# Self-attention phase: order of the tensor engine's work within a head pair

A Trainium2 kernel in raw Bass, reviewed for correctness before it was run.

## The reference

~~~python
import numpy as np
import jax
import jax.numpy as jnp
def _softmax(x, axis=-1):
    return jax.nn.softmax(x, axis=axis)
def _gelu(x):
    return jax.nn.gelu(x, approximate=True)
def _silu(x):
    return jax.nn.silu(x)
def _sigmoid(x):
    return jax.nn.sigmoid(x)
def _layernorm(x, axis=-1, eps=1e-05):
    m = jnp.mean(x, axis=axis, keepdims=True)
    v = jnp.var(x, axis=axis, keepdims=True)
    return (x - m) / jnp.sqrt(v + eps)
def _scatter_add(tgt, idx, src, axis=0):
    return tgt.at[idx].add(src)
def _segment_sum(src, seg, n):
    return jax.ops.segment_sum(src, seg, n)
kernel_name = 'mk_decoder_postln_d1_seqx_r4_2c579a'
def setup_inputs(seed: int=0):
    np.random.seed(seed)
    _w = jnp.asarray
    def _rec_inputs():
        import jax
        import jax.numpy as jnp
        _rk = jax.random.key(seed)
        x = -0.0002928 + 1 * jax.random.normal(jax.random.fold_in(_rk, 1), (8, 512, 256), jnp.float32)
        _lenS = 512 - jax.random.randint(jax.random.fold_in(_rk, 7), (8,), 0, max(1, 512 // 4) + 1, jnp.int32)
        _lenS2 = 1024 - jax.random.randint(jax.random.fold_in(_rk, 8), (8,), 0, max(1, 1024 // 4) + 1, jnp.int32)
        _ctx_1024P = jax.random.normal(jax.random.fold_in(_rk, 11), (8, 16, 256), jnp.float32)
        _ctx_1024c = jax.random.dirichlet(jax.random.fold_in(_rk, 511), 0.3 * jnp.ones((16,), jnp.float32), (8, 1024))
        _ctx_1024t = jnp.einsum('bsk,bkd->bsd', _ctx_1024c, _ctx_1024P)
        _ctx_1024t = _ctx_1024t * jax.lax.rsqrt(jnp.mean(jnp.square(_ctx_1024t)) + 1e-12) * 0.953939
        ctx_1024 = -1.39393e-06 + 0.999914 * (_ctx_1024t + 0.3 * jax.random.normal(jax.random.fold_in(_rk, 611), (8, 1024, 256), jnp.float32))
        return (x, ctx_1024)
    x, ctx_1024 = _rec_inputs()
    def _L0_attn_setup():
        import jax, jax.numpy as jnp
        import numpy as np
        B, T, D = (1, 512, 256)
        H, S, LV = (16, 64, 12)
        HD = D // H
        NEG = -1e+30
        def _level_matrix(length, num_levels):
            t = np.arange(length)
            xor = t[:, None] ^ t[None, :]
            lv = np.zeros((length, length), dtype=np.int32)
            for k in range(num_levels - 1):
                lv += (xor >= 1 << k).astype(np.int32)
            return jnp.asarray(lv)
        def _forward(x, Wq, Wk, Wv, Wdl, Wdt, Wout, A_log, dt_bias, Lp, ln_g, ln_b):
            Bb, Tt, Dd = x.shape
            Q = (x @ Wq.T).reshape(Bb, Tt, H, S)
            K = (x @ Wk.T).reshape(Bb, Tt, H, S)
            V = (x @ Wv.T).reshape(Bb, Tt, H, HD)
            dl = (x @ Wdl.T).reshape(Bb, Tt, H, LV)
            A = -jnp.exp(A_log)
            dt = jax.nn.softplus(x @ Wdt.T + dt_bias)
            g = A[None, None, :] * dt
            Lam = jax.nn.softplus(Lp[None, None] * dl)
            cg = jnp.cumsum(g, axis=1)
            diff = cg[:, :, None, :] - cg[:, None, :, :]
            tri = np.tril(np.ones((Tt, Tt), dtype=bool))
            decay = jnp.exp(jnp.where(tri[None, :, :, None], diff, NEG))
            levels = _level_matrix(Tt, LV)
            lam_ts = jnp.take_along_axis(Lam[:, :, :, None, :], levels[None, :, None, :, None], axis=-1)[..., 0]
            scores = jnp.einsum('bthd,bshd->bhts', Q, K) * S ** (-0.5)
            Wmat = scores * jnp.transpose(decay, (0, 3, 1, 2)) * jnp.transpose(lam_ts, (0, 2, 1, 3))
            Y = jnp.einsum('bhts,bshd->bthd', Wmat, V).reshape(Bb, Tt, H * HD)
            o = Y @ Wout.T + x
            mu = o.mean(-1, keepdims=True)
            var = ((o - mu) ** 2).mean(-1, keepdims=True)
            return (o - mu) * jax.lax.rsqrt(var + 1e-05) * ln_g + ln_b
        ks = jax.random.split(jax.random.key(seed), 8)
        n = jax.random.normal
        w = 0.02
        return {'x': n(ks[0], (B, T, D), jnp.float32), 'Wq': n(ks[1], (H * S, D), jnp.float32) * w, 'Wk': n(ks[2], (H * S, D), jnp.float32) * w, 'Wv': n(ks[3], (H * HD, D), jnp.float32) * w, 'Wdl': n(ks[4], (H * LV, D), jnp.float32) * w, 'Wdt': n(ks[5], (H, D), jnp.float32) * w, 'Wout': n(ks[6], (D, H * HD), jnp.float32) * w, 'A_log': jnp.log(jnp.arange(1, H + 1, dtype=jnp.float32)), 'dt_bias': n(ks[7], (H,), jnp.float32), 'Lp': jnp.ones((H, LV), jnp.float32), 'ln_g': jnp.ones((D,), jnp.float32), 'ln_b': jnp.zeros((D,), jnp.float32)}
    _L0_attn_all = _L0_attn_setup()
    _L0_attn_in = {k: v for k, v in _L0_attn_all.items() if k in ('Wq', 'Wk', 'Wv', 'Wdl', 'Wdt', 'Wout', 'A_log', 'dt_bias', 'Lp', 'ln_g', 'ln_b')}
    del _L0_attn_all
    def _L0_xattn_setup():
        import jax, jax.numpy as jnp
        import numpy as np
        DIM = 256
        NUM_HEADS = 16
        HEAD_DIM = DIM // NUM_HEADS
        SCALE = HEAD_DIM ** (-0.5)
        key = jax.random.key(seed)
        ks = jax.random.split(key, 8)
        B, QL, KL = (2, 512, 512)
        s = DIM ** (-0.5)
        return {'q': jax.random.normal(ks[0], (B, QL, DIM), jnp.float32), 'k': jax.random.normal(ks[1], (B, KL, DIM), jnp.float32), 'v': jax.random.normal(ks[2], (B, KL, DIM), jnp.float32), 'Wq': jax.random.normal(ks[3], (DIM, DIM), jnp.float32) * s, 'Wk': jax.random.normal(ks[4], (DIM, DIM), jnp.float32) * s, 'Wv': jax.random.normal(ks[5], (DIM, DIM), jnp.float32) * s, 'Wo': jax.random.normal(ks[6], (DIM, DIM), jnp.float32) * s, 'bo': jax.random.normal(ks[7], (DIM,), jnp.float32) * 0.02}
    _L0_xattn_all = _L0_xattn_setup()
    _L0_xattn_in = {k: v for k, v in _L0_xattn_all.items() if k in ('Wq', 'Wk', 'Wv', 'Wo', 'bo')}
    del _L0_xattn_all
    def _L0_ffn_setup():
        import jax, jax.numpy as jnp
        import numpy as np
        B, S, D, E, H, K = (64, 512, 256, 32, 1024, 8)
        key = jax.random.key(seed)
        k0, k1, k2, k3 = jax.random.split(key, 4)
        x = jax.random.normal(k0, (B, S, D), jnp.float32)
        gate_w = jax.random.normal(k1, (E, D), jnp.float32) * (1.0 / np.sqrt(D))
        gate_b = jnp.zeros((E,), jnp.float32)
        w1 = jax.random.normal(k2, (E, D + 1, H), jnp.float32) * (1.0 / np.sqrt(D + 1))
        w2 = jax.random.normal(k3, (E, H + 1, D), jnp.float32) * (1.0 / np.sqrt(H + 1))
        return {'x': x, 'gate_w': gate_w, 'gate_b': gate_b, 'w1': w1, 'w2': w2}
    _L0_ffn_all = _L0_ffn_setup()
    _L0_ffn_in = {k: v for k, v in _L0_ffn_all.items() if k in ('gate_w', 'gate_b', 'w1', 'w2')}
    del _L0_ffn_all
    return {'x': x, 'ctx_1024': ctx_1024, 'L0_attn_Wq': _L0_attn_in['Wq'], 'L0_attn_Wk': _L0_attn_in['Wk'], 'L0_attn_Wv': _L0_attn_in['Wv'], 'L0_attn_Wdl': _L0_attn_in['Wdl'], 'L0_attn_Wdt': _L0_attn_in['Wdt'], 'L0_attn_Wout': _L0_attn_in['Wout'], 'L0_attn_A_log': _L0_attn_in['A_log'], 'L0_attn_dt_bias': _L0_attn_in['dt_bias'], 'L0_attn_Lp': _L0_attn_in['Lp'], 'L0_attn_ln_g': _L0_attn_in['ln_g'], 'L0_attn_ln_b': _L0_attn_in['ln_b'], 'L0_xattn_Wq': _L0_xattn_in['Wq'], 'L0_xattn_Wk': _L0_xattn_in['Wk'], 'L0_xattn_Wv': _L0_xattn_in['Wv'], 'L0_xattn_Wo': _L0_xattn_in['Wo'], 'L0_xattn_bo': _L0_xattn_in['bo'], 'L0_ffn_gate_w': _L0_ffn_in['gate_w'], 'L0_ffn_gate_b': _L0_ffn_in['gate_b'], 'L0_ffn_w1': _L0_ffn_in['w1'], 'L0_ffn_w2': _L0_ffn_in['w2']}
def reference(x, ctx_1024, L0_attn_Wq, L0_attn_Wk, L0_attn_Wv, L0_attn_Wdl, L0_attn_Wdt, L0_attn_Wout, L0_attn_A_log, L0_attn_dt_bias, L0_attn_Lp, L0_attn_ln_g, L0_attn_ln_b, L0_xattn_Wq, L0_xattn_Wk, L0_xattn_Wv, L0_xattn_Wo, L0_xattn_bo, L0_ffn_gate_w, L0_ffn_gate_b, L0_ffn_w1, L0_ffn_w2):
    import jax
    import jax.numpy as jnp
    def _L0_attn_ref(x, Wq, Wk, Wv, Wdl, Wdt, Wout, A_log, dt_bias, Lp, ln_g, ln_b):
        import jax, jax.numpy as jnp
        import numpy as np
        B, T, D = (1, 512, 256)
        H, S, LV = (16, 64, 12)
        HD = D // H
        NEG = -1e+30
        def _level_matrix(length, num_levels):
            t = np.arange(length)
            xor = t[:, None] ^ t[None, :]
            lv = np.zeros((length, length), dtype=np.int32)
            for k in range(num_levels - 1):
                lv += (xor >= 1 << k).astype(np.int32)
            return jnp.asarray(lv)
        def _forward(x, Wq, Wk, Wv, Wdl, Wdt, Wout, A_log, dt_bias, Lp, ln_g, ln_b):
            Bb, Tt, Dd = x.shape
            Q = (x @ Wq.T).reshape(Bb, Tt, H, S)
            K = (x @ Wk.T).reshape(Bb, Tt, H, S)
            V = (x @ Wv.T).reshape(Bb, Tt, H, HD)
            dl = (x @ Wdl.T).reshape(Bb, Tt, H, LV)
            A = -jnp.exp(A_log)
            dt = jax.nn.softplus(x @ Wdt.T + dt_bias)
            g = A[None, None, :] * dt
            Lam = jax.nn.softplus(Lp[None, None] * dl)
            cg = jnp.cumsum(g, axis=1)
            diff = cg[:, :, None, :] - cg[:, None, :, :]
            tri = np.tril(np.ones((Tt, Tt), dtype=bool))
            decay = jnp.exp(jnp.where(tri[None, :, :, None], diff, NEG))
            levels = _level_matrix(Tt, LV)
            lam_ts = jnp.take_along_axis(Lam[:, :, :, None, :], levels[None, :, None, :, None], axis=-1)[..., 0]
            scores = jnp.einsum('bthd,bshd->bhts', Q, K) * S ** (-0.5)
            Wmat = scores * jnp.transpose(decay, (0, 3, 1, 2)) * jnp.transpose(lam_ts, (0, 2, 1, 3))
            Y = jnp.einsum('bhts,bshd->bthd', Wmat, V).reshape(Bb, Tt, H * HD)
            o = Y @ Wout.T + x
            mu = o.mean(-1, keepdims=True)
            var = ((o - mu) ** 2).mean(-1, keepdims=True)
            return (o - mu) * jax.lax.rsqrt(var + 1e-05) * ln_g + ln_b
        return _forward(x, Wq, Wk, Wv, Wdl, Wdt, Wout, A_log, dt_bias, Lp, ln_g, ln_b)
    def _L0_xattn_ref(q, k, v, Wq, Wk, Wv, Wo, bo):
        import jax, jax.numpy as jnp
        import numpy as np
        DIM = 256
        NUM_HEADS = 16
        HEAD_DIM = DIM // NUM_HEADS
        SCALE = HEAD_DIM ** (-0.5)
        B, QL, _ = q.shape
        KL = k.shape[1]
        qh = (q @ Wq.T).reshape(B, QL, NUM_HEADS, HEAD_DIM)
        kh = (k @ Wk.T).reshape(B, KL, NUM_HEADS, HEAD_DIM)
        vh = (v @ Wv.T).reshape(B, KL, NUM_HEADS, HEAD_DIM)
        attn = jnp.einsum('bnhc,bmhc->bhnm', qh, kh) * SCALE
        attn = jax.nn.softmax(attn, axis=-1)
        out = jnp.einsum('bhnm,bmhc->bnhc', attn, vh).reshape(B, QL, DIM)
        return out @ Wo.T + bo
    def _L0_ffn_ref(x, gate_w, gate_b, w1, w2):
        import jax, jax.numpy as jnp
        import numpy as np
        B, S, D, E, H, K = (64, 512, 256, 32, 1024, 8)
        b, s, d = x.shape
        logits = jnp.einsum('bsd,ed->bse', x, gate_w) + gate_b
        probs = jax.nn.softmax(logits, axis=-2)
        vals_t, idx_t = jax.lax.top_k(probs.transpose(0, 2, 1), K)
        vals = vals_t.transpose(0, 2, 1)
        idx = idx_t.transpose(0, 2, 1)
        flat_idx = idx.reshape(b, K * E)
        tok = jnp.take_along_axis(x, flat_idx[:, :, None], axis=1)
        tok = tok.reshape(b, K, E, d)
        merged = jnp.einsum('bked,bke->bed', tok, vals)
        ones = jnp.ones(merged.shape[:-1] + (1,), merged.dtype)
        h = jnp.einsum('bei,eih->beh', jnp.concatenate([merged, ones], -1), w1)
        h = jax.nn.gelu(h, approximate=False)
        o = jnp.einsum('bej,ejo->beo', jnp.concatenate([h, ones], -1), w2)
        out_tok = jnp.einsum('beo,bke->bkeo', o, vals).reshape(b, K * E, d)
        out = jnp.zeros_like(x).at[jnp.arange(b)[:, None], flat_idx].add(out_tok)
        return out
    x = _layernorm(x + _L0_attn_ref(x, L0_attn_Wq, L0_attn_Wk, L0_attn_Wv, L0_attn_Wdl, L0_attn_Wdt, L0_attn_Wout, L0_attn_A_log, L0_attn_dt_bias, L0_attn_Lp, L0_attn_ln_g, L0_attn_ln_b), axis=-1)
    x = _layernorm(x + _L0_xattn_ref(x, ctx_1024, ctx_1024, L0_xattn_Wq, L0_xattn_Wk, L0_xattn_Wv, L0_xattn_Wo, L0_xattn_bo), axis=-1)
    x = _layernorm(x + _L0_ffn_ref(x, L0_ffn_gate_w, L0_ffn_gate_b, L0_ffn_w1, L0_ffn_w2), axis=-1)
    return x
_drawn_inputs = setup_inputs
def setup_inputs(seed=0):
    import zlib
    import numpy as np
    out = dict(_drawn_inputs(seed))
    spreads = {'L0_attn_Lp': (1.0, 0.6),
     'L0_attn_ln_g': (1.0, 0.2),
     'L0_attn_ln_b': (0.0, 0.1),
     'L0_ffn_gate_b': (0.0, 0.8)}
    factors = {'L0_attn_Wq': 8.0,
     'L0_attn_Wk': 8.0,
     'L0_attn_Wv': 8.0,
     'L0_attn_Wdl': 8.0,
     'L0_attn_Wdt': 8.0,
     'L0_attn_Wout': 8.0,
     'L0_attn_A_log': 8.0,
     'L0_attn_dt_bias': 8.0,
     'L0_xattn_bo': 3.165}
    for name, (base, spread) in spreads.items():
        noise = np.random.default_rng([zlib.crc32(name.encode()), seed]).standard_normal(out[name].shape)
        drawn = base * np.exp(spread * noise) if base else spread * noise
        out[name] = jnp.asarray(drawn.astype(out[name].dtype))
    for name, factor in factors.items():
        out[name] = (out[name] * factor).astype(out[name].dtype)
    return out
~~~

## The kernel before

This version passed the check below.

Parts that the change does not touch are left out, as marked.

~~~python
from contextlib import ExitStack
import numpy as np
import concourse.bass as bass
from concourse import mybir
F32 = mybir.dt.float32
BF16 = mybir.dt.bfloat16
ALU = mybir.AluOpType
ACT = mybir.ActivationFunctionType
AX_X = mybir.AxisListType.X
P = 128
B, T, D = 8, 512, 256
H, S, HD = 16, 64, 16
LV, NL = 12, 10
KV = 1024
E, F, TOP = 32, 1024, 8
G = T // P
KD = D // P
PAIRS = H // 2
BLK = 32
BANK = 512
EG = 4
GROUPS = E // EG
FC = F // P
WCOLS = EG * KD * F
assert WCOLS == EG * FC * D
EPS = 1e-5
NV = D + H * LV
BH = B * H
# ... lines 29 to 37 left out
NCONST = 16
# ... lines 39 to 66 left out
def prologue(nc, sh, dram):
    with ExitStack() as ctx:
        def sb(name, shape, dt=F32):
            return ctx.enter_context(nc.sbuf_tensor(name, shape, dt))
        def sem(name):
            return ctx.enter_context(nc.semaphore(name))
# ... lines 73 to 82 left out
        psD = ctx.enter_context(nc.psum_tensor("pro_ps", [P, BANK], F32))
        psT = ctx.enter_context(nc.psum_tensor("pro_psT", [P, 5, G, P], F32))
# ... lines 85 to 106 left out
        def _(pool):
            nc.gpsimd.memset(wdt[:], 0.0).then_inc(wz, 1)
            nc.gpsimd.memset(sh.ident[:], 1.0)
            nc.gpsimd.memset(sh.identb[:], 1.0).then_inc(ident0, 1)
            pool.wait_ge(ident0, 1)
            for t in (sh.ident, sh.identb):
                nc.gpsimd.affine_select(out=t[:], in_=t[:], compare_op=ALU.is_equal, fill=0.0, base=0,
                                        pattern=[[-1, P]], channel_multiplier=1).then_inc(ident_ok, 1)
# ... lines 115 to 117 left out
        def _(pe):
# ... lines 119 to 128 left out
            for n in range(5):
                src = cg[:] if n == 4 else dist[:, n, :]
                for g in range(G):
                    last = nc.tensor.transpose(psT[:, n, g, :], src[:, g * P:(g + 1) * P], sh.ident[:])
                last.then_inc(tr_done, 1)
        @block.vector
# ... lines 135 to 178 left out
SECTIONS = ("pro", "first", "mid", "last", "tail")
class Lane:
# ... lines 181 to 197 left out
    def position(self, sec, name):
        if name[0] == "before":
            return self.index["mid"][name[1:]] - self.per_batch
        return self.index[sec][name]
# ... lines 202 to 214 left out
def sa_jobs(section):
# ... lines 216 to 219 left out
    for i in range(PAIRS if now else 6):
        a += [(n, i) for n, lag in (("qk", 0), ("state", 2), ("ktok", 1), ("near", 2))
              if sa_pair(section, i, lag) is not None]
        v += [("nearT", i)] * (sa_pair(section, i, 3) is not None)
# ... lines 224 to 234 left out
ACT_SLOTS, DVE_SLOTS = 2, 4
SA_ACT = Lane({s: sa_jobs(s)[0] for s in SECTIONS}, ACT_SLOTS)
SA_DVE = Lane({s: sa_jobs(s)[1] for s in SECTIONS}, DVE_SLOTS)
SCALE = S ** -0.5
POLY = {4: (0, 3), 5: (3, 6), 6: (6, 9)}
def self_attention(nc, sh, dram):
    with ExitStack() as ctx:
        def sb(name, shape, dt=F32):
            return ctx.enter_context(nc.sbuf_tensor(name, shape, dt))
        def sem(name):
            return ctx.enter_context(nc.semaphore(name))
        wq, wk = sb("wq", [P, KD, H * S]), sb("wk", [P, KD, H * S])
        wvl, wo = sb("wvl", [P, KD, NV]), sb("wo", [P, KD, D])
        lp = sb("lp", [P, H * LV])
        lng, lnb = sb("lng", [P, D]), sb("lnb", [P, D])
        xt, xtv = sb("xt", [P, KD, T]), sb("xtv", [P, KD, T])
        VL = sb("VL", [P, G, NV])
        V = sb("V", [P, G, H, BLK])
        zl = sb("zl", [P, G, H, LV])
        ul = sb("ul", [P, G * H * LV])
        lam = sb("lam", [P, G, H, LV])
        LC = sb("LC", [P, 10])
        VPF = sb("VPF", [P, G, 8, H])
        VP = sb("VP", [P, 2, G, 8, 2 * HD])
        upper = sb("upper", [P, G, H, 4])
        CF = sb("CF", [P, 16, H])
        diff = sb("diff", [P, H, G, BLK])
        cgb = sb("cgb", [P, H, G])
        EA, EB = sb("EA", [P, H * G, 8]), sb("EB", [P, H * G, 16])
        BL = sb("BL", [P, 5, H * G])
        LF = sb("LF", [P, H, G, BLK])
        NEAR = sb("NEAR", [P, H, G, BLK])
        QK = sb("QK", [P, 4, 2 * T])
        KB = sb("KB", [P, 2, T // BLK, 2, BLK])
        Kt = sb("Kt", [P, T])
        Mst = sb("Mst", [P, 16, 2 * HD])
        Wn = sb("Wn", [P, 2, 2, G, BLK])
        WT = sb("WT", [P, 2, 2, G, P])
        nearT = sb("nearT", [P, 2, P])
        tmp = sb("tmp", [P, G, 4, 2 * HD])
        Y = sb("Y", [P, G, H * HD])
        YT = sb("YT", [P, KD, T])
        o, n1 = sb("o", [P, G, D]), sb("n1", [P, G, D])
        stats, mv = sb("stats", [P, G, 6]), sb("mv", [P, G, 2])
        rstd, shift = sb("rstd", [P, G, 1]), sb("shift", [P, G, 1])
        psA = ctx.enter_context(nc.psum_tensor("psA", [P, ACT_SLOTS, 2 * BANK], F32))
        psV = ctx.enter_context(nc.psum_tensor("psV", [P, DVE_SLOTS, BANK], F32))
        w_loaded, x_loaded, xv_loaded, zeroed = (
            sem("sa_w_loaded"), sem("sa_x_loaded"), sem("sa_xv_loaded"), sem("sa_zeroed"))
        act_full, act_evac = sem("sa_act_full"), sem("sa_act_evac")
        dve_full, dve_evac = sem("sa_dve_full"), sem("sa_dve_evac")
        z_ready, expz, poly_ready, lam_used = (
            sem("sa_z_ready"), sem("sa_expz"), sem("sa_poly_ready"), sem("sa_lam_used"))
        spread, diff_ready, decay_ready = sem("sa_spread"), sem("sa_diff_ready"), sem("sa_decay_ready")
        v_copied, vp_ready, wt_ready = sem("sa_v_copied"), sem("sa_vp_ready"), sem("sa_wt_ready")
        y_ready, var, rstd_ready, n1_ready = sem("sa_y_ready"), sem("sa_var"), sem("sa_rstd"), sem("sa_n1_ready")
        block = ctx.enter_context(nc.Block())
        coefficients = _log1p_coefficients()
        x_of = lambda b: dram["xT"][:, bass.ds(b * T, T)].rearrange("(k p) t -> p k t", p=P)
        @block.sync
        def _(sp):
            sp.dma_start(xtv[:], x_of(0)).then_inc(xv_loaded, 16)
            sp.dma_start(wvl[:, :, 0:D], dram["WvT"].rearrange("(k p) n -> p k n", p=P)).then_inc(w_loaded, 16)
            sp.dma_start(wvl[:, :, D:], dram["WdlT"].rearrange("(k p) n -> p k n", p=P)).then_inc(w_loaded, 16)
            for dst, src in ((lp, "Lp"), (lng, "ln_g"), (lnb, "ln_b")):
                sp.dma_start(dst[:], dram[src].broadcast_to([P, dst.shape[1]])).then_inc(w_loaded, 16)
            sp.dma_start(xt[:], x_of(0)).then_inc(x_loaded, 16)
            for dst, src in ((wq, "WqT"), (wk, "WkT"), (wo, "WoutT")):
                sp.dma_start(dst[:], dram[src].rearrange("(k p) n -> p k n", p=P)).then_inc(w_loaded, 16)
            def body(sec, b):
                now, prev, nxt = flags(sec)
                if now and nxt:
                    sp.wait_ge(act_full, SA_ACT.count(sec, b, ("qk", 0)))
                    sp.dma_start(xtv[:], x_of(b + 1)).then_inc(xv_loaded, 16)
                    sp.wait_ge(act_full, SA_ACT.count(sec, b, ("qk", PAIRS - 1)))
                    sp.dma_start(xt[:], x_of(b + 1)).then_inc(x_loaded, 16)
            sections(sp, body)
            sp.wait_ge(x_loaded, 16 * B)
        @block.tensor
        def _(pe):
            def body(sec, b):
                now, prev, nxt = flags(sec)
                def before(i, name):
                    return (name, i - 1) if i else ("before", name, PAIRS - 1)
                def take_a(name, after=None):
                    pe.wait_ge(act_evac, SA_ACT.latest(sec, b, (name, 0), (after, ACT_SLOTS)))
                    return psA[:, SA_ACT.slot(sec, name)]
                def take_v(name):
                    pe.wait_ge(dve_evac, SA_DVE.count(sec, b, name))
                    return psV[:, SA_DVE.slot(sec, name)]
                def evacuated_a(name):
                    pe.wait_ge(act_evac, SA_ACT.latest(sec, b, (name, ACT_SLOTS)))
                def project_values(bn):
                    for n in range(2):
                        out = take_a(("vl", n))
                        if n == 0:
                            pe.wait_ge(xv_loaded, bn * 16 + 16)
                        for g in range(2):
                            for k in range(KD):
                                last = nc.tensor.matmul(out[:, g * BANK:g * BANK + NV],
                                                        xtv[:, k, (2 * n + g) * P:(2 * n + g + 1) * P], wvl[:, k, :],
                                                        start=(k == 0), stop=(k == KD - 1))
                        last.then_inc(act_full, 1)
                def transpose_y(k):
                    out = take_a(("yT", k))
                    pe.wait_ge(y_ready, b * 2 + 1 if k == 0 else b * 2)
                    for g in range(G):
                        last = nc.tensor.transpose(out[:, g * P:(g + 1) * P], Y[:, g, k * P:(k + 1) * P], sh.ident[:])
                    last.then_inc(act_full, 1)
                if sec == "pro":
                    pe.wait_ge(w_loaded, 16 * 8)
                    pe.wait_ge(zeroed, 3)
                    project_values(0)
                    return
                for i in range(PAIRS if now else 6):
                    p = sa_pair(sec, i, 0)
                    if p is not None:
                        out = take_a(("qk", i))
                        if i == 0:
                            pe.wait_ge(x_loaded, b * 16 + 16)
                        for n, w in enumerate((wq, wk)):
                            for k in range(KD):
                                last = nc.tensor.matmul(out[:, n * T:(n + 1) * T], w[:, k, p * P:(p + 1) * P], xt[:, k, :],
                                                        start=(k == 0), stop=(k == KD - 1))
                        last.then_inc(act_full, 1)
                    p = sa_pair(sec, i, 3)
                    if p is not None:
                        out = take_v(("nearT", i))
                        evacuated_a(before(i, "near"))
                        for hh in range(2):
                            last = nc.tensor.transpose(out[:, hh * P:(hh + 1) * P], nearT[:, hh, :], sh.ident[:])
                        last.then_inc(dve_full, 1)
                    p = sa_pair(sec, i, 2)
                    if p is not None:
                        out = take_a(("state", i), after=before(i, "ktok"))
                        pe.wait_ge(vp_ready, b * PAIRS + (i - 2 + 1))
                        for g, (s0, n) in enumerate(((0, 8), (4, 4), (8, 4), (12, 3))):
                            last = nc.tensor.matmul(out[:, 32 * s0:32 * (s0 + n)], Kt[:, g * P:(g + 1) * P],
                                                    VP[:, p % 2, g, 0:n, :],
                                                    start=(g == 0), stop=(g == G - 1), skip_group_check=True)
                        last.then_inc(act_full, 1)
                    p = sa_pair(sec, i, 1)
                    if p is not None:
                        out = take_a(("ktok", i), after=before(i, "qk"))
                        for g in range(G):
                            last = nc.tensor.transpose(out[:, g * P:(g + 1) * P],
                                                       QK[:, p % 4, T + g * P:T + (g + 1) * P], sh.ident[:])
                        last.then_inc(act_full, 1)
                        out = take_v(("score", i))
                        for g in range(G):
                            for j in range(P // BLK):
                                n = g * (P // BLK) + j
                                last = nc.tensor.matmul(
                                    out[j * BLK:(j + 1) * BLK, g * 2 * BLK:(g + 1) * 2 * BLK],
                                    QK[:, p % 4, n * BLK:(n + 1) * BLK], KB[:, p % 2, n, :, :],
                                    start=True, stop=True)
                        last.then_inc(dve_full, 1)
                    p = sa_pair(sec, i, 2)
                    if p is not None:
                        out = take_v(("far", i))
                        evacuated_a(("state", i))
                        for g, (s0, n) in enumerate(((0, 3), (3, 4), (7, 4), (11, 5))):
                            last = nc.tensor.matmul(out[:, 32 * s0:32 * (s0 + n)],
                                                    QK[:, p % 4, g * P:(g + 1) * P], Mst[:, s0:s0 + n, :],
                                                    start=(g == 0), stop=(g == G - 1), skip_group_check=True)
                        last.then_inc(dve_full, 1)
                        out = take_a(("near", i))
                        pe.wait_ge(wt_ready, b * PAIRS + (i - 2 + 1))
                        if p == 0:
                            pe.wait_ge(v_copied, b + 1)
                        for hh in range(2):
                            for g in range(G):
                                last = nc.tensor.matmul(out[g * BLK:(g + 1) * BLK, hh * P:(hh + 1) * P],
                                                        V[:, g, 2 * p + hh, :], WT[:, p % 2, hh, g, :],
                                                        start=True, stop=True)
                        last.then_inc(act_full, 1)
                    if i == 2 and nxt:
                        project_values(b + 1)
                    if i == 3 and prev:
                        transpose_y(1)
                    if i == 7 and now:
                        transpose_y(0)
                    if i in (4, 5) and prev:
                        for g in (2 * i - 8, 2 * i - 7):
                            out = take_v(("out", g))
                            if g == 0:
                                evacuated_a(("yT", 1))
                            for k in range(KD):
                                last = nc.tensor.matmul(out[:, 0:D], YT[:, k, g * P:(g + 1) * P], wo[:, k, :],
                                                        start=(k == 0), stop=(k == KD - 1))
                            last.then_inc(dve_full, 1)
            sections(pe, body)
            pe.drain()
        @block.scalar
        def _(act):
            def body(sec, b):
                now, prev, nxt = flags(sec)
                bn = b + 1 if now else 0
                def full(name):
                    act.wait_ge(act_full, SA_ACT.count(sec, b, name))
                    return psA[:, SA_ACT.slot(sec, name)]
                def evacuate_values():
                    if now:
                        act.wait_ge(v_copied, b + 1)
                    for n in range(2):
                        src = full(("vl", n))
                        nc.scalar.copy(VL[:, 2 * n:2 * n + 2, :], src.rearrange("p (g c) -> p g c", c=BANK)[:, :, 0:NV]
                                       ).then_inc(act_evac, 1)
                def level_exponentials():
                    act.wait_ge(z_ready, bn + 1)
                    nc.scalar.activation(ul[:], zl[:].rearrange("p g h l -> p (g h l)"), ACT.Abs)
                    act.drain()
                    nc.scalar.activation(ul[:], ul[:], ACT.Exp, scale=-1.0).then_inc(expz, 1)
                def decays():
                    act.wait_ge(diff_ready, bn + 1)
                    nc.scalar.activation(diff[:], diff[:], ACT.Abs)
                    act.drain()
                    nc.scalar.activation(diff[:], diff[:], ACT.Exp, scale=-1.0).then_inc(decay_ready, 1)
                def normalise(r):
                    act.wait_ge(rstd_ready, b * 2 + (r - 1))
                    for g in range(G):
                        dst = n1[:, g, :] if r == 0 else sh.x[:, bass.ds((b - 1) * G, G), :][:, g, :]
                        last = nc.scalar.activation(dst, o[:, g, :], ACT.Identity, bias=shift[:, g, 0:1],
                                                    scale=rstd[:, g, 0:1])
                    last.then_inc(n1_ready, 1)
                if sec == "pro":
                    act.nop().then_inc(act_evac, ACT_SLOTS)
                    act.wait_ge(zeroed, 3)
                    evacuate_values()
                    level_exponentials()
                    decays()
                    return
                for i in range(PAIRS):
                    if now:
                        src = full(("qk", i))
                        nc.scalar.copy(QK[:, i % 4, :], src)
                        for hh in range(2):
                            r = slice(S * hh, S * hh + S)
                            last = nc.scalar.copy(KB[r, i % 2, :, hh, :], src[r, T:2 * T].rearrange("q (n s) -> q n s", s=BLK))
                        last.then_inc(act_evac, 1)
                    if i == 6 and prev:
                        normalise(0)
                    if i < (PAIRS if now else 6) and sa_pair(sec, i, 2) is not None:
                        src = full(("state", i))[:, 0:512].rearrange("q (s c) -> q s c", c=32)
                        for hh in range(2):
                            r, c = slice(S * hh, S * hh + S), slice(HD * hh, HD * hh + HD)
                            nc.scalar.copy(Mst[r, 0:15, c], src[r, 0:15, c])
                            last = nc.scalar.copy(Mst[r, 15:16, c], src[r, 7:8, c])
                        last.then_inc(act_evac, 1)
                    if sa_pair(sec, i, 1) is not None:
                        nc.scalar.copy(Kt[:], full(("ktok", i))[:, 0:T]).then_inc(act_evac, 1)
                    if sa_pair(sec, i, 2) is not None:
                        nc.scalar.copy(nearT[:].rearrange("q h t -> q (h t)"), full(("near", i))[:, 0:2 * P]
                                       ).then_inc(act_evac, 1)
                    if i == 2 and nxt:
                        evacuate_values()
                    if i == 3 and prev:
                        nc.scalar.copy(YT[:, 1, :], full(("yT", 1))[:, 0:T]).then_inc(act_evac, 1)
                    if i == 3 and nxt:
                        level_exponentials()
                    if i == 5 and nxt:
                        decays()
                    if i == 7 and now:
                        nc.scalar.copy(YT[:, 0, :], full(("yT", 0))[:, 0:T]).then_inc(act_evac, 1)
                    if i == 7 and prev:
                        normalise(1)
            sections(act, body)
        @block.gpsimd
        def _(pool):
            nc.gpsimd.memset(V[:], 0.0).then_inc(zeroed, 1)
            nc.gpsimd.memset(VP[:], 0.0)
            nc.gpsimd.memset(VPF[:], 0.0)
            for n, c in enumerate(coefficients):
                nc.gpsimd.memset(LC[:, n:n + 1], c)
            nc.gpsimd.memset(LC[:, 9:10], 0.0)
            nc.gpsimd.memset(KB[:], 0.0)
            nc.gpsimd.memset(Mst[:], 0.0).then_inc(zeroed, 1)
            nc.gpsimd.memset(WT[:], 0.0).then_inc(zeroed, 1)
            pool.drain()
            pool.wait_ge(w_loaded, 16 * 8)
            def body(sec, b):
                now, prev, nxt = flags(sec)
                bn = b + 1 if now else 0
                zf, lamf = zl[:].rearrange("p g h l -> p (g h l)"), lam[:].rearrange("p g h l -> p (g h l)")
                nz = G * H * LV
                def coefficient(n):
                    return LC[:, n:n + 1].broadcast_to([P, nz])
                def level_logits():
                    pool.wait_ge(act_evac, SA_ACT.count(sec, b, ("vl", 1)) + ACT_SLOTS)
                    if now:
                        pool.wait_ge(lam_used, b + 1)
                    nc.gpsimd.tensor_tensor(zl[:].rearrange("p g h l -> p g (h l)"), VL[:, :, D:NV],
                                            lp[:].unsqueeze(1).broadcast_to([P, G, H * LV]), ALU.mult).then_inc(z_ready, 1)
# ... lines 528 to 545 left out
                def decayed_values(i):
# ... lines 547 to 549 left out
                    if prev or i >= 3:
                        before = ("state", i - 1) if i else ("before", "state", PAIRS - 1)
                        pool.wait_ge(act_full, SA_ACT.latest(sec, b, (before, 0)))
                    for g in range(G):
                        n = 8 if g == 0 else 4
# ... lines 555 to 571 left out
                def copy_values():
                    if prev:
                        pool.wait_ge(act_full, SA_ACT.count(sec, b, ("near", 1)))
                    for g in range(G):
                        last = nc.gpsimd.tensor_tensor(V[:, g, :, 0:HD], VL[:, g, 0:D].rearrange("p (h c) -> p h c", c=HD),
# ... lines 577 to 755 left out
QUADS, KT = 4, KV // P
STEPS = QUADS * KT
LEAD = 12
TAIL_STEPS = 20
CA_SCALE = HD ** -0.5
ROWS = 6 * HD
Q_PARTS = (0, 0, 1, 0, 2, 1)
K_PARTS = (0, 1, 0, 2, 0, 1)
# ... lines 764 to 800 left out
CA_ACT = Lane({s: ca_jobs(s)[0] for s in SECTIONS}, 2)
CA_DVE = Lane({s: ca_jobs(s)[1] for s in SECTIONS}, 3)
def per_batch(sec, b, n, k):
    return b * n + k
def cross_attention(nc, sh, dram):
    with ExitStack() as ctx:
        def sb(name, shape, dt=F32):
            return ctx.enter_context(nc.sbuf_tensor(name, shape, dt))
        def sem(name):
            return ctx.enter_context(nc.semaphore(name))
        early, half, scores, values = Region(sh.w1[0]), Region(sh.w2[0]), Region(sh.w1[1]), Region(sh.w2[1])
        KP, QP = early.take(2, 3, KV, dt=BF16), early.take(2, 3, T, dt=BF16)
# ... lines 813 to 824 left out
        NM = sb("NM", [P, 8, 16], BF16)
        nmT = sb("nmT", [48, P], BF16)
        OT = sb("OT", [P, T])
        rec = sb("rec", [P, G, 4])
        O = sb("O", [P, G, D])
# ... lines 830 to 836 left out
        psA = ctx.enter_context(nc.psum_tensor("cpsA", [P, 2, 2 * BANK], F32))
        psV = ctx.enter_context(nc.psum_tensor("cpsV", [P, 3, BANK], F32))
        acc = ctx.enter_context(nc.psum_tensor("cacc", [P, BANK], F32))
        w_loaded, ctx_loaded, zeroed = sem("ca_w"), sem("ca_ctx"), sem("ca_zeroed")
        act_full, act_evac = sem("ca_act_full"), sem("ca_act_evac")
        dve_full, dve_evac = sem("ca_dve_full"), sem("ca_dve_evac")
        whole_ready, parts_ready = sem("ca_whole_ready"), sem("ca_parts_ready")
# ... lines 844 to 868 left out
        def _(sp):
# ... lines 870 to 884 left out
            def body(sec, b):
# ... lines 886 to 889 left out
                if now:
                    if prev:
                        sp.wait_ge(act_full, CA_ACT.count(sec, b, ("s", 0, 1)))
                    stack(b, 1)
                    if nxt:
                        sp.wait_ge(act_full, CA_ACT.count(sec, b, ("v", 1)))
                        sp.dma_start(cT[:], ctx_b(b + 1)).then_inc(ctx_loaded, 16)
                    else:
                        sp.wait_ge(stacked, b * 384 + 384)
                        sp.wait_ge(act_full, CA_ACT.count(sec, b, ("v", 1)))
                        load_group_weights(sp, sh, dram, 1, 0, 0)
                    stack_max(b, 1)
                    stack_max(b, 2)
                    if not nxt:
                        sp.wait_ge(act_full, CA_ACT.count(sec, b, ("s", 16, 1)))
                        load_group_weights(sp, sh, dram, 2, 0, 0)
                    if nxt:
                        sp.wait_ge(act_full, CA_ACT.count(sec, b, ("s", 16, 1)))
                        stack(b + 1, 0)
                if prev:
                    sp.wait_ge(p8_ready, b)
                    sp.dma_start(sh.p8_dram[:, bass.ds((b - 1) * T, T)], P8).then_inc(p8_saved, 16)
                if now:
# ... lines 913 to 915 left out
                    else:
                        sp.wait_ge(act_full, CA_ACT.count(sec, b, ("s", STEPS - 1, 1)))
                        load_group_weights(sp, sh, dram, 1, 1, EG)
                        sp.wait_ge(av_done, B * STEPS)
# ... lines 920 to 923 left out
        def _(pe):
            def body(sec, b):
                now, prev, nxt = flags(sec)
                def take_a(name, after=None):
                    pe.wait_ge(act_evac, CA_ACT.latest(sec, b, (name, 0), (after, 2)))
                    return psA[:, CA_ACT.slot(sec, name)]
                def take_v(name, after=None):
                    pe.wait_ge(dve_evac, CA_DVE.latest(sec, b, (name, 0), (after, 3)))
                    return psV[:, CA_DVE.slot(sec, name)]
                def evacuated_a(name):
                    pe.wait_ge(act_evac, CA_ACT.count(sec, b, name) + 2)
                def transpose_x(name, src):
                    out = take_a(name)
                    for k in range(KD):
                        for g in range(G):
                            last = nc.tensor.transpose(out[:, k * T + g * P:k * T + (g + 1) * P],
                                                       src[:, g, k * P:(k + 1) * P], sh.ident[:])
                    last.then_inc(act_full, 1)
                def project_k(hk):
                    out = take_a(("k", hk))
                    for n in range(2):
                        for k in range(KD):
                            last = nc.tensor.matmul(out[:, n * BANK:(n + 1) * BANK], wk[:, k, hk * P:(hk + 1) * P],
                                                    cT[:, k, n * BANK:(n + 1) * BANK], start=(k == 0), stop=(k == KD - 1))
                    last.then_inc(act_full, 1)
                def project_q():
                    out = take_a("q", after="x1T")
                    for hk in range(2):
                        for k in range(KD):
                            last = nc.tensor.matmul(out[:, hk * T:(hk + 1) * T], wq[:, k, hk * P:(hk + 1) * P], x1T[:, k, :],
                                                    start=(k == 0), stop=(k == KD - 1))
                    last.then_inc(act_full, 1)
                def project_v(hv):
                    out = take_a(("v", hv))
                    for c in range(KT):
                        for k in range(KD):
                            last = nc.tensor.matmul(out[:, c * P:(c + 1) * P], cT[:, k, c * P:(c + 1) * P],
                                                    wv[:, k, hv * P:(hv + 1) * P], start=(k == 0), stop=(k == KD - 1))
                    last.then_inc(act_full, 1)
                def max_scores(pos, *ks):
                    q = pos // KT % QUADS
# ... lines 965 to 1001 left out
                def o_transposes(bb, q):
                    out = take_v(("otr", q))
                    pe.wait_ge(acc_evac, bb * QUADS + q + 2)
                    for g in range(G):
                        last = nc.tensor.transpose(out[:, g * P:(g + 1) * P], OT[:, g * P:(g + 1) * P], sh.ident[:])
                    last.then_inc(dve_full, 1)
                if sec == "pro":
# ... lines 1009 to 1020 left out
                for s in range(STEPS if now else TAIL_STEPS):
                    q, c = s // KT, s % KT
                    if now:
                        if c == 0:
                            pe.wait_ge(nm_stacked, (b * QUADS + q + 1) * 16)
                        for pp in range(2):
                            out = take_a(("s", s, pp))
                            for n in range(2):
                                hh = 4 * (q % 2) + 2 * pp + n
                                last = nc.tensor.matmul(out[:, n * T:(n + 1) * T],
                                                        Kst[q // 2][0:ROWS + 3, hh, c * P:(c + 1) * P],
                                                        Qst[q // 2][0:ROWS + 3, hh, :], start=True, stop=True)
                            last.then_inc(act_full, 1)
                    if prev:
                        if s == 2:
# ... lines 1036 to 1052 left out
                        if s == 17:
                            pe.wait_ge(p8_ready, b)
                            out = take_v("p8T")
                            for g in range(G):
                                last = nc.tensor.transpose(out[:, g * P:(g + 1) * P], P8p[:, g * P:(g + 1) * P],
                                                           sh.ident[:])
                            last.then_inc(dve_full, 1)
                        if s == 18:
                            out = take_v("mg", after="p8T")
                            for g in range(G):
                                last = nc.tensor.matmul(out[0:E, 0:D], P8T[:, g, :], o2[:, g, :],
                                                        start=(g == 0), stop=(g == G - 1))
                            last.then_inc(dve_full, 1)
                        if s == 19:
                            out = take_v("mT", after="mg")
                            for k in range(KD):
                                last = nc.tensor.transpose(out[:, k * P:(k + 1) * P],
                                                           mgp[:].rearrange("e (p k) -> e k p", k=KD)[:, k, :], sh.ident[:])
                            last.then_inc(dve_full, 1)
                    if now and c == 2 and q:
# ... lines 1073 to 1114 left out
        def _(act):
            act.nop().then_inc(act_evac, 2)
            act.nop().then_inc(acc_evac, 1)
            def body(sec, b):
                now, prev, nxt = flags(sec)
                def full(name):
                    act.wait_ge(act_full, CA_ACT.count(sec, b, name))
                    return psA[:, CA_ACT.slot(sec, name)]
                def to_rows(name, dst):
# ... lines 1124 to 1313 left out
def experts(nc, sh, dram):
    with ExitStack() as ctx:
        def sb(name, shape, dt=F32):
            return ctx.enter_context(nc.sbuf_tensor(name, shape, dt))
        def sem(name):
            return ctx.enter_context(nc.semaphore(name))
# ... lines 1320 to 1325 left out
        psH = ctx.enter_context(nc.psum_tensor("psH", [P, 2 * BANK], F32))
        psT = ctx.enter_context(nc.psum_tensor("psHT", [P, FC, P], F32))
        psO = [ctx.enter_context(nc.psum_tensor(f"psO_{n}", [P, BANK], F32)) for n in range(2)]
        psB = ctx.enter_context(nc.psum_tensor("psB", [P, BANK], F32))
# ... lines 1330 to 1354 left out
        def _(pe):
# ... lines 1356 to 1358 left out
            for c in range(FC):
                last = nc.tensor.transpose(psB[:, c * E:(c + 1) * E],
                                           b1r[:].rearrange("e (p c) -> e c p", c=FC)[:, c, :], sh.ident[0:E, 0:E])
            last.then_inc(b1_full, 1)
            pe.wait_ge(zeroed, 1)
            with pe.Fori(0, GROUPS // 2) as it:
                for n in range(2):
# ... lines 1366 to 1377 left out
                    for c in range(FC):
                        last = nc.tensor.transpose(psT[:, c, :], hS[:].rearrange("q (p c) -> q c p", c=FC)[:, c, :],
                                                   sh.ident[:])
                    last.then_inc(ht_full, 1)
                    pe.wait_ge(h_ready, it * 2 + n + 1)
# ... lines 1383 to 1421 left out
def combine(nc, sh, dram, out):
    with ExitStack() as ctx:
        def sb(name, shape, dt=F32):
            return ctx.enter_context(nc.sbuf_tensor(name, shape, dt))
        def sem(name):
            return ctx.enter_context(nc.semaphore(name))
# ... lines 1428 to 1435 left out
        ps = [ctx.enter_context(nc.psum_tensor(f"psC_{n}", [P, G, D], F32)) for n in range(2)]
# ... lines 1437 to 1507 left out
def decoder_layer(nc, dram, out):
    sh = Shared()
    with ExitStack() as ctx:
        sh.x = ctx.enter_context(nc.sbuf_tensor("x_tok", [P, B * G, D], F32))
        sh.ident = ctx.enter_context(nc.sbuf_tensor("ident", [P, P], F32))
        sh.identb = ctx.enter_context(nc.sbuf_tensor("identb", [P, P], BF16))
        sh.mhalf = ctx.enter_context(nc.sbuf_tensor("mhalf", [P, 8], F32))
        sh.eps = ctx.enter_context(nc.sbuf_tensor("eps", [P, 8], F32))
        sh.mT = ctx.enter_context(nc.sbuf_tensor("mT", [P, KD, E, B], F32))
        sh.p8_dram = nc.dram_tensor("p8_scratch", (E, B * T), F32, kind="Internal").ap()
        sh.o_dram = nc.dram_tensor("o_scratch", (E, B * D), F32, kind="Internal").ap()
        with ExitStack() as attn:
            sh.dec = attn.enter_context(nc.sbuf_tensor("dec", [P, G, 4, BH], F32))
            sh.cgT = attn.enter_context(nc.sbuf_tensor("cgT", [P, G, BH], F32))
            sh.tconst = attn.enter_context(nc.sbuf_tensor("tconst", [P, NCONST], F32))
            prologue(nc, sh, dram)
            self_attention(nc, sh, dram)
        with ExitStack() as weights:
            sh.w1, sh.w2 = ([weights.enter_context(nc.sbuf_tensor(f"w{k}_{n}", [P, WCOLS], F32)) for n in range(2)]
                            for k in (1, 2))
            sh.w1_loaded, sh.w2_loaded = ([weights.enter_context(nc.semaphore(f"w{k}_loaded_{n}")) for n in range(2)]
# ... lines 1529 to 1534 left out
def kernel(**inputs):
# ... lines 1536 to 1540 left out
    arrays = {
# ... lines 1542 to 1546 left out
        "dt_bias": np.ascontiguousarray(np.tile(a["L0_attn_dt_bias"], B)[:, None]),
        "A_log": np.ascontiguousarray(np.tile(a["L0_attn_A_log"], B)[:, None]),
# ... lines 1549 to 1554 left out
    dram = {n: nc.dram_tensor("in_" + n, v.shape, mybir.dt.from_np(v.dtype), kind="ExternalInput").ap()
            for n, v in arrays.items()}
    out = nc.dram_tensor("out_y", (B, T, D), F32, kind="ExternalOutput").ap()
# ... lines 1558 to 1561 left out
~~~

## The change

In the self-attention phase the tensor engine works through head pairs in a software pipeline, with one PSUM lane evacuated by the scalar engine and another by the vector engine. The change issues the block-diagonal score matmuls of the lagging pair ahead of the transposes that turn its keys token-major. The vector engine, which has the long chain from scores to weights, then receives its input earlier and need not wait behind a scalar-lane slot. Job order inside each lane, slot numbers and semaphore totals are meant to stay as they were.

~~~diff
--- before.py
+++ after.py
@@ -374,13 +374,8 @@
                                                     start=(g == 0), stop=(g == G - 1), skip_group_check=True)
                         last.then_inc(act_full, 1)
                     p = sa_pair(sec, i, 1)
                     if p is not None:
-                        out = take_a(("ktok", i), after=before(i, "qk"))
-                        for g in range(G):
-                            last = nc.tensor.transpose(out[:, g * P:(g + 1) * P],
-                                                       QK[:, p % 4, T + g * P:T + (g + 1) * P], sh.ident[:])
-                        last.then_inc(act_full, 1)
                         out = take_v(("score", i))
                         for g in range(G):
                             for j in range(P // BLK):
                                 n = g * (P // BLK) + j
@@ -388,8 +383,13 @@
                                     out[j * BLK:(j + 1) * BLK, g * 2 * BLK:(g + 1) * 2 * BLK],
                                     QK[:, p % 4, n * BLK:(n + 1) * BLK], KB[:, p % 2, n, :, :],
                                     start=True, stop=True)
                         last.then_inc(dve_full, 1)
+                        out = take_a(("ktok", i), after=before(i, "qk"))
+                        for g in range(G):
+                            last = nc.tensor.transpose(out[:, g * P:(g + 1) * P],
+                                                       QK[:, p % 4, T + g * P:T + (g + 1) * P], sh.ident[:])
+                        last.then_inc(act_full, 1)
                     p = sa_pair(sec, i, 2)
                     if p is not None:
                         out = take_v(("far", i))
                         evacuated_a(("state", i))
~~~

## The check

The check is the build for the chip, then a run in the instruction-level simulator with its race detector on. The run must end, and the outputs must be finite and agree with the reference within bounds. The ways it can end:

A. it passes
B. a data race: two accesses to the same memory (SBUF, PSUM or DRAM) that nothing orders, a PSUM bank conflict among them
C. a semaphore race: a wait that different increments can meet, or an increment or clear that is not ordered with a wait and can change what the wait sees
D. deadlock or hang: instructions wait on each other for ever, whether the build finds the cycle, the simulator stops, or the run times out
E. NaN or inf turns up in an output or on the way
F. wrong values: finite, but they differ from the reference by more than the check allows
G. a read of memory that was never written or still holds another tile's data, or an access out of bounds
H. the build refuses the kernel: no space, an operand or instruction that the hardware rules do not allow, or a check of the builder such as low-precision accumulation
I. the chip stops the program with an error

## The review, before the run

**Lane order.** The scalar lane is still issued as `qk, state, ktok, near`, as `sa_jobs` lists it. The vector lane still issues `nearT`, `score`, `far`. Each job keeps its one `then_inc`, so totals of `act_full` and `dve_full` are unchanged and evacuators meet jobs in the same order.

**PSUM.** `psA` takes four banks and `psV` four. Scores go to a `psV` slot and transposes to a `psA` slot, so the swap puts no two engines on one bank. `take_v(("score", i))` still waits for its own slot.

**Operands of the score matmuls.** They read `QK[:, p % 4, ...]` and `KB[:, p % 2, n, :, :]`, with p = i - 1. The scalar engine writes both while evacuating `("qk", i - 1)`, and its `act_evac` increment follows the second `KB` copy. In the old order `take_a(("ktok", i), after=before(i, "qk"))` came first on the tensor queue. Its wait on `act_evac` covered the scores as well as the transposes. Now the scores precede it, and `take_v` waits only on `dve_evac`, which says nothing about the scalar engine. An earlier wait must therefore cover them.

**Steady state.** The lane runs `qk(i-1), state(i-1), ktok(i-1), near(i-1), qk(i)`. `take_a(("qk", i))` needs the job two places back evacuated, normally `ktok(i-1)`, which the scalar engine finishes after `qk(i-1)`. That is safe.
- At i = 0 of a batch with a predecessor, the job two back is late in the previous batch, and `state` also waits for the previous `ktok`. Safe.
- In the tail there is no `qk`, but `take_a(("state", i), after=before(i, "ktok"))` covers pair 7. Safe.

**Section `first`, b = 0.** The lane begins vl0 (0), vl1 (1), qk0 (2), qk1 (3), ktok1 (4), qk2 (5). No `state` or `near` exists yet at i = 1. `act_evac` starts at `ACT_SLOTS` = 2.
- `take_a(("qk", 1))` waits for position + 1 = 4, which is 2 plus the two `vl` evacuations. It does not require qk0.
- Next comes `score(1)` with p = 0. `nearT` (lag 3) and `state` (lag 2) do not run, so neither adds a wait. As the first vector-lane job, `score(1)` should find its slot free.
- The wait for qk0, `act_evac` >= 5, now comes after the scores.

Nothing orders the scalar writes of `QK[:, 0, :]` and `KB[r, 0, :, hh, :]` before the tensor reads. The Trainium skill ("Trainium Architecture — The Big Picture") says engines run in parallel and meet only through semaphores.

At i = 2, `take_a(("qk", 2))` waits for 6, so qk1 is evacuated and pair 1 is covered. The gap is one trip, pair 0 of batch 0.

**Timing of that trip.** The scalar engine still has `level_exponentials()` and `decays()` to run in `pro` before it evacuates qk0. The tensor engine needs only the two `qk` products, so it probably reads first. `QK` has no memset, so the read may see never-written NaN; `KB` was zeroed by gpsimd. The later scalar write then conflicts with the read. Whichever comes first, the accesses are unordered.

**Reuse.** `qk(i+1)` evacuation overwrites the `KB` half that `score(i)` frees only in the following trip; `KB[i % 2]` is rewritten after `act_full` of `qk(i+2)`, issued after `score(i+1)`. `QK` has four buffers. `Kt` is read by `state` before the `ktok` that refills it. All safe.

**Deadlock.** The scores wait for less than before, and `ktok` depends on no consumer of the scores. No cycle appears. Shapes, dtypes and numerics are untouched.

The least trusted place is the score block at i = 1 of `first`. Detection as an unordered access is most likely; a report of NaN or an unwritten read could come earlier.

A 0.04, B 0.68, C 0.02, D 0.02, E 0.11, F 0.02, G 0.10, H 0.005, I 0.005

Forecast: B

## The result

The version read memory that it had not written, or went out of bounds.

~~~text
RuntimeError: Attempt to read data for sbuf tensor QK (id: 51) accessed memory that's uninitialized
~~~

## The repair

A later version passed the same check. Against the failing version:

~~~diff
--- before.py
+++ after.py
@@ -370,27 +370,28 @@
                         pe.wait_ge(vp_ready, b * PAIRS + (i - 2 + 1))
                         for g, (s0, n) in enumerate(((0, 8), (4, 4), (8, 4), (12, 3))):
                             last = nc.tensor.matmul(out[:, 32 * s0:32 * (s0 + n)], Kt[:, g * P:(g + 1) * P],
                                                     VP[:, p % 2, g, 0:n, :],
                                                     start=(g == 0), stop=(g == G - 1), skip_group_check=True)
                         last.then_inc(act_full, 1)
                     p = sa_pair(sec, i, 1)
                     if p is not None:
                         out = take_v(("score", i))
+                        evacuated_a(before(i, "qk"))
                         for g in range(G):
                             for j in range(P // BLK):
                                 n = g * (P // BLK) + j
                                 last = nc.tensor.matmul(
                                     out[j * BLK:(j + 1) * BLK, g * 2 * BLK:(g + 1) * 2 * BLK],
                                     QK[:, p % 4, n * BLK:(n + 1) * BLK], KB[:, p % 2, n, :, :],
                                     start=True, stop=True)
                         last.then_inc(dve_full, 1)
-                        out = take_a(("ktok", i), after=before(i, "qk"))
+                        out = take_a(("ktok", i))
                         for g in range(G):
                             last = nc.tensor.transpose(out[:, g * P:(g + 1) * P],
                                                        QK[:, p % 4, T + g * P:T + (g + 1) * P], sh.ident[:])
                         last.then_inc(act_full, 1)
                     p = sa_pair(sec, i, 2)
                     if p is not None:
                         out = take_v(("far", i))
                         evacuated_a(("state", i))
                         for g, (s0, n) in enumerate(((0, 3), (3, 4), (7, 4), (11, 5))):
~~~

## Which parts matter

Each of these was run through the same check:

- only the part of the repair at lines 379 to 379 (from `for g in range(G):`) of the failing version: passed the check
- only the part of the repair at lines 387 to 387 (from `out = take_a(("ktok", i), after=before(i, "qk"))`) of the failing version: read memory that it had not written, or went out of bounds, as before

## Why

**The fault.** The score matmuls read `QK[:, p % 4, n * BLK:(n + 1) * BLK]`, which the scalar engine fills in `nc.scalar.copy(QK[:, i % 4, :], src)`. The `act_evac` increment for that job hangs on the last `KB` copy after it.

Before the change, `out = take_a(("ktok", i), after=before(i, "qk"))` stood ahead of the scores on the tensor queue. Its `act_evac` wait, written for the transposes, also protected the scores. After the change it stands behind them. `take_v(("score", i))` waits only on `dve_evac`, which the scalar engine's copies do not raise.

**Where it opens.** Most trips stay covered because earlier scalar-lane waits reach past the previous `qk`. The start of section `first` is different. Counting lane positions from the visible job order gives vl0 = 0, vl1 = 1, qk0 = 2, qk1 = 3, ktok1 = 4. `act_evac` starts at 2, from `act.nop().then_inc(act_evac, ACT_SLOTS)`.

- Evacuation of qk0 brings `act_evac` to 5.
- `take_a(("qk", 1))` at i = 1 needs only 4, which vl0 and vl1 supply.
- At i = 1, `state` (lag 2) and `nearT` (lag 3) do not run, so they add no wait.
- The scores of pair 0 then read `QK[:, 0, ...]`.
- The wait for 5 comes only afterwards, with `ktok`.

Meanwhile the scalar engine must finish `level_exponentials()` and `decays()`, each with its own semaphore wait, before it evacuates qk0. The tensor engine arrived first. No visible line initialises `QK`, whereas `KB` is cleared by `nc.gpsimd.memset(KB[:], 0.0)`. This fits the message, which names `QK` and not `KB`.

**The repair.** `evacuated_a(before(i, "qk"))` before the score loop restores the lost order. It uses the same job and the same `ACT_SLOTS` offset as the former `after=` argument. The scores therefore wait for the very increment that follows the `QK` and `KB` writes. This is a cure: it orders the reader after the writer and does not merely fill `QK` with something. The run with only this line passed the check.

The other part, dropping `after=before(i, "qk")` from the `ktok` line, has nothing to do with the fault. Applied alone, it failed as before. With the new line ahead of it on the same queue, the argument is redundant, so removing it is tidying.

**Not settled.** The message names no instruction, trip or engine. That the read belongs to i = 1 of `first` is a count from the code, and `Lane.latest` and parts of `sa_jobs` are left out. The runs do not show whether a memset of `QK` would have turned this into a race report (not run). They also do not show whether any later trip was open as well.

## On a chip

The hazard would be there too, though no chip run is shown: the missing order is in the program, so the tensor engine could multiply stale SBUF bytes as the queries of pair 0 of batch 0 and give wrong scores without an error. The Trainium skill's architecture page ("Trainium Architecture — The Big Picture") says that engines run in parallel, meet only through semaphores, and that unsynchronised access to the same memory is a real hazard. How often the tensor engine would win there depends on timing that nothing shown measures.

## The review in hindsight

The review found the cause, the wait that stopped covering the scores, and the trip, but chose B with 0.68 and gave G only 0.10.

The decisive step was right: "It does not require qk0." It came from counting 4 against 5 on `act_evac`.

The choice of letter went wrong at "Whichever comes first, the accesses are unordered." That is true of the program but does not answer which failure comes first. The review had already written that the tensor engine "probably reads first" and that "`QK` has no memset, so the read may see never-written NaN". On that order there is no earlier write for the read to conflict with, and the read itself is of unwritten memory. Its own two facts pointed to G.

The first clause under "Reuse" is garbled. The second clause carries the argument: `KB[i % 2]` is rewritten only after `act_full` of `qk(i+2)`, which the tensor engine issues after `score(i+1)`.

## What to carry to other kernels

When work on one engine's queue is reordered, list for each moved block which earlier wait covered each operand, since a wait written for one block may be the only guard of the next. Steady-state trips can hide the loss, so count the semaphore in the first trips, where lagged jobs are absent and add no waits. To forecast how an unordered read after write shows up, ask which side arrives first and whether the buffer was ever initialised: here a first-use read that came early was reported as uninitialised memory.
